# A change to a kernel

A Trainium2 kernel in Tile for eight cores. Each change is traced through the code before it is run; then its result is given, and at the end why.

## The reference

~~~python
import numpy as np
import jax
import jax.numpy as jnp
def _softmax(x, axis=-1):
    return jax.nn.softmax(x, axis=axis)
def _gelu(x):
    return jax.nn.gelu(x, approximate=True)
def _silu(x):
    return jax.nn.silu(x)
def _sigmoid(x):
    return jax.nn.sigmoid(x)
def _layernorm(x, axis=-1, eps=1e-05):
    m = jnp.mean(x, axis=axis, keepdims=True)
    v = jnp.var(x, axis=axis, keepdims=True)
    return (x - m) / jnp.sqrt(v + eps)
def _scatter_add(tgt, idx, src, axis=0):
    return tgt.at[idx].add(src)
def _segment_sum(src, seg, n):
    return jax.ops.segment_sum(src, seg, n)
kernel_name = 'mk_recurrent_d1_jaxref_r8_bebc3c'
def setup_float32(seed: int=0):
    np.random.seed(seed)
    _w = jnp.asarray
    def _L0_attn_setup():
        import jax, jax.numpy as jnp
        import numpy as np
        B, T, D, DF, K = (4, 256, 128, 2, 7)
        H = D * DF
        def _causal_dwconv(v, w, b):
            lhs = v.transpose(0, 2, 1)
            rhs = w[:, None, :]
            y = jax.lax.conv_general_dilated(lhs, rhs, window_strides=(1,), padding=[(w.shape[-1] - 1, 0)], dimension_numbers=('NCH', 'OIH', 'NCH'), feature_group_count=w.shape[0])
            return y.transpose(0, 2, 1) + b
        def _ssm(v, log_decay, mix_w, mix_b):
            decay = jax.nn.sigmoid(log_decay)
            a = jnp.broadcast_to(decay, v.shape)
            def comb(c1, c2):
                a1, b1 = c1
                a2, b2 = c2
                return (a1 * a2, b1 * a2 + b2)
            _, y = jax.lax.associative_scan(comb, (a, v), axis=1)
            return y @ mix_w + mix_b
        key = jax.random.key(0)
        ks = jax.random.split(key, 8)
        sc = 0.02
        return {'x': jax.random.normal(ks[0], (B, T, D), jnp.float32), 'norm_gamma': jnp.ones((D,), jnp.float32), 'norm_beta': jnp.zeros((D,), jnp.float32), 'in_w': jax.random.normal(ks[1], (D, 2 * H), jnp.float32) * sc, 'in_b': jnp.zeros((2 * H,), jnp.float32), 'dw_w': jax.random.normal(ks[2], (H, K), jnp.float32) * sc, 'dw_b': jnp.zeros((H,), jnp.float32), 'log_decay': jax.random.normal(ks[3], (H,), jnp.float32), 'mix_w': jax.random.normal(ks[4], (H, H), jnp.float32) * sc, 'mix_b': jnp.zeros((H,), jnp.float32), 'out_w': jax.random.normal(ks[5], (H, D), jnp.float32) * sc, 'out_b': jnp.zeros((D,), jnp.float32)}
    _L0_attn_in = _L0_attn_setup()
    def _L0_ffn_setup():
        import jax, jax.numpy as jnp
        import numpy as np
        D_MODEL = 128
        HIDDEN = 512
        NUM_EXPERTS = 8
        TOP_K = 2
        DEPTH = 12
        DEPTH_SCALE = 1.0 / np.sqrt(DEPTH)
        key = jax.random.key(0)
        k_x, k_r, k_g, k_u, k_d = jax.random.split(key, 5)
        s_in = 1.0 / np.sqrt(D_MODEL)
        s_hid = 1.0 / np.sqrt(HIDDEN)
        return {'x': jax.random.normal(k_x, (2, 256, D_MODEL), dtype=jnp.float32), 'Wr': jax.random.normal(k_r, (D_MODEL, NUM_EXPERTS), dtype=jnp.float32) * s_in, 'Wg': jax.random.normal(k_g, (NUM_EXPERTS, D_MODEL, HIDDEN), dtype=jnp.float32) * s_in, 'Wu': jax.random.normal(k_u, (NUM_EXPERTS, D_MODEL, HIDDEN), dtype=jnp.float32) * s_in, 'Wd': jax.random.normal(k_d, (NUM_EXPERTS, HIDDEN, D_MODEL), dtype=jnp.float32) * s_hid}
    _L0_ffn_in = _L0_ffn_setup()
    _d = {'L0_attn_x': _L0_attn_in['x'], 'L0_attn_norm_gamma': _L0_attn_in['norm_gamma'], 'L0_attn_norm_beta': _L0_attn_in['norm_beta'], 'L0_attn_in_w': _L0_attn_in['in_w'], 'L0_attn_in_b': _L0_attn_in['in_b'], 'L0_attn_dw_w': _L0_attn_in['dw_w'], 'L0_attn_dw_b': _L0_attn_in['dw_b'], 'L0_attn_log_decay': _L0_attn_in['log_decay'], 'L0_attn_mix_w': _L0_attn_in['mix_w'], 'L0_attn_mix_b': _L0_attn_in['mix_b'], 'L0_attn_out_w': _L0_attn_in['out_w'], 'L0_attn_out_b': _L0_attn_in['out_b'], 'L0_ffn_Wr': _L0_ffn_in['Wr'], 'L0_ffn_Wg': _L0_ffn_in['Wg'], 'L0_ffn_Wu': _L0_ffn_in['Wu'], 'L0_ffn_Wd': _L0_ffn_in['Wd']}
    _x0 = _d['L0_attn_x']
    _d['L0_attn_x'] = jax.random.normal(jax.random.fold_in(jax.random.key(0), 1), (16, 512, 128), dtype=_x0.dtype)
    del _x0
    return _d
def reference_float32(L0_attn_x, L0_attn_norm_gamma, L0_attn_norm_beta, L0_attn_in_w, L0_attn_in_b, L0_attn_dw_w, L0_attn_dw_b, L0_attn_log_decay, L0_attn_mix_w, L0_attn_mix_b, L0_attn_out_w, L0_attn_out_b, L0_ffn_Wr, L0_ffn_Wg, L0_ffn_Wu, L0_ffn_Wd):
    def _L0_attn_ref(x, norm_gamma, norm_beta, in_w, in_b, dw_w, dw_b, log_decay, mix_w, mix_b, out_w, out_b):
        import jax, jax.numpy as jnp
        import numpy as np
        B, T, D, DF, K = (4, 256, 128, 2, 7)
        H = D * DF
        def _causal_dwconv(v, w, b):
            lhs = v.transpose(0, 2, 1)
            rhs = w[:, None, :]
            y = jax.lax.conv_general_dilated(lhs, rhs, window_strides=(1,), padding=[(w.shape[-1] - 1, 0)], dimension_numbers=('NCH', 'OIH', 'NCH'), feature_group_count=w.shape[0])
            return y.transpose(0, 2, 1) + b
        def _ssm(v, log_decay, mix_w, mix_b):
            decay = jax.nn.sigmoid(log_decay)
            a = jnp.broadcast_to(decay, v.shape)
            def comb(c1, c2):
                a1, b1 = c1
                a2, b2 = c2
                return (a1 * a2, b1 * a2 + b2)
            _, y = jax.lax.associative_scan(comb, (a, v), axis=1)
            return y @ mix_w + mix_b
        res = x
        mu = x.mean(-1, keepdims=True)
        var = x.var(-1, keepdims=True)
        xn = (x - mu) * jax.lax.rsqrt(var + 1e-05) * norm_gamma + norm_beta
        u = xn @ in_w + in_b
        g, v = jnp.split(u, 2, axis=-1)
        g = jax.nn.sigmoid(g)
        v = _causal_dwconv(v, dw_w, dw_b) + _ssm(v, log_decay, mix_w, mix_b)
        y = g * v @ out_w + out_b
        return res + y
    def _L0_ffn_ref(x, Wr, Wg, Wu, Wd):
        import jax, jax.numpy as jnp
        import numpy as np
        D_MODEL = 128
        HIDDEN = 512
        NUM_EXPERTS = 8
        TOP_K = 2
        DEPTH = 12
        DEPTH_SCALE = 1.0 / np.sqrt(DEPTH)
        B, T, C = x.shape
        flat_x = x.reshape(-1, C)
        logits = flat_x @ Wr
        top_vals, top_idx = jax.lax.top_k(logits, TOP_K)
        rw = jax.nn.softmax(top_vals.astype(jnp.float32), axis=-1).astype(x.dtype)
        combine = jnp.sum(rw[..., None] * jax.nn.one_hot(top_idx, NUM_EXPERTS, dtype=x.dtype), axis=1)
        g = jnp.einsum('nc,ech->neh', flat_x, Wg)
        u = jnp.einsum('nc,ech->neh', flat_x, Wu)
        h = jax.nn.silu(g) * u
        eo = jnp.einsum('neh,ehc->nec', h, Wd) * DEPTH_SCALE
        out = jnp.einsum('ne,nec->nc', combine, eo)
        return out.reshape(B, T, C)
    x = L0_attn_x
    xn = _layernorm(x, axis=-1)
    s = _L0_attn_ref(xn, L0_attn_norm_gamma, L0_attn_norm_beta, L0_attn_in_w, L0_attn_in_b, L0_attn_dw_w, L0_attn_dw_b, L0_attn_log_decay, L0_attn_mix_w, L0_attn_mix_b, L0_attn_out_w, L0_attn_out_b)
    g = _silu(_L0_ffn_ref(xn, L0_ffn_Wr, L0_ffn_Wg, L0_ffn_Wu, L0_ffn_Wd))
    x = x + s * g
    return x
_drawn_inputs = setup_float32
def setup_float32(seed=0):
    import zlib
    import numpy as np
    out = dict(_drawn_inputs(seed))
    spreads = {'L0_attn_norm_gamma': (1.0, 0.6),
     'L0_attn_norm_beta': (0.0, 0.8),
     'L0_attn_in_b': (0.0, 0.8),
     'L0_attn_dw_b': (0.0, 2.0),
     'L0_attn_mix_b': (0.0, 2.0),
     'L0_attn_out_b': (0.0, 2.0)}
    factors = {'L0_attn_in_w': 8.0,
     'L0_attn_dw_w': 171.409,
     'L0_attn_log_decay': 8.0,
     'L0_attn_mix_w': 8.0,
     'L0_attn_out_w': 8.0}
    for name, (base, spread) in spreads.items():
        noise = np.random.default_rng([zlib.crc32(name.encode()), seed]).standard_normal(out[name].shape)
        drawn = base * np.exp(spread * noise) if base else spread * noise
        out[name] = jnp.asarray(drawn.astype(out[name].dtype))
    for name, factor in factors.items():
        out[name] = (out[name] * factor).astype(out[name].dtype)
    return out
def setup_inputs():
    return {k: jnp.asarray(v).astype(jnp.bfloat16) for k, v in setup_float32(0).items()}
def reference(**inputs):
    out = reference_float32(**{k: v.astype(jnp.float32) for k, v in inputs.items()})
    return jax.tree.map(lambda v: v.astype(jnp.bfloat16), out)
~~~

## The kernel

This version passes the check below.

~~~python
import concourse.bass as bass
import concourse.tile as tile
from concourse import mybir
from concourse.libnrt import get_dma_mask_from_physical, logical_to_physical_core_id, PhysicalAddress
from concourse.masks import make_identity, make_upper_triangular
F32 = mybir.dt.float32
BF = mybir.dt.bfloat16
I32 = mybir.dt.int32
ACT = mybir.ActivationFunctionType
OP = mybir.AluOpType
AX = mybir.AxisListType
ET = mybir.EngineType
NE, HID, T, KC = 8, 512, 512, 7
CAP = 104
EPS = 1e-5
DSCALE = float(1.0 / (12.0 ** 0.5))
def input_shard_spec():
    return {"L0_attn_x": (("core_a", "core_b", "hbm"), None, None)}
def kernel(tc, ins, outs):
    groups = [list(range(8))]
    with (
        tc.sbuf_pool(name="const", bufs=1) as cp,
        tc.sbuf_pool(name="work", bufs=3) as kp,
        tc.psum_pool(name="ps", bufs=1) as pp,
    ):
        recv = cp.tile([128, 16, 512], BF, name="recv")
        with tc.collective(replica_groups=groups, sems=4, shared_outs=[recv[:]]) as cc:
            Kern(tc, ins, outs[0], cc, recv, cp, kp, pp).run()
class Kern:
    def __init__(self, tc, ins, out, cc, recv, cp, kp, pp):
        self.tc, self.nc, self.ins, self.out = tc, tc.nc, ins, out
        self.cc, self.recv, self.cp, self.kp, self.pp = cc, recv, cp, kp, pp
    def t(self, shape, dt, name):
        return self.cp.tile(shape, dt, name=name)
    def bank(self, i):
        return self.PS[:, i, :]
    def bankb(self, i):
        return self.PS[:, i, :].bitcast(BF)[:, 0:512].rearrange("p (n c) -> p n c", n=4)
    def load(self):
        nc, ins, t = self.nc, self.ins, self.t
        S, D = nc.scalar, nc.sync
        self.X = t([128, 8, 128], BF, "X")
        for s in range(2):
            (D if s == 0 else S).dma_start(out=self.X[:, 4 * s : 4 * s + 4, :], in_=ins["L0_attn_x"][s].rearrange("(p n) c -> p n c", n=4))
        def vec(nm, k, eng):
            v = t([128, k], BF, "v_" + nm)
            eng.dma_start(out=v[:], in_=ins["L0_attn_" + nm][:].rearrange("(k p) -> p k", p=128))
            return v
        self.inw = t([128, 512], BF, "inw")
        D.dma_start(out=self.inw[:], in_=ins["L0_attn_in_w"][:, :])
        self.dww = t([128, 2, KC], BF, "dww")
        S.dma_start(out=self.dww[:], in_=ins["L0_attn_dw_w"][:, :].rearrange("(m p) k -> p m k", p=128))
        self.wr = t([128, NE], BF, "wr")
        S.dma_start(out=self.wr[:], in_=ins["L0_ffn_Wr"][:, :])
        self.gam = vec("norm_gamma", 1, D)
        self.bet = vec("norm_beta", 1, D)
        self.inb = vec("in_b", 4, D)
        self.ldc = vec("log_decay", 2, D)
        self.mxw = t([128, 2, 256], BF, "mxw")
        D.dma_start(out=self.mxw[:], in_=ins["L0_attn_mix_w"][:, :].rearrange("(m p) k -> p m k", p=128))
        self.dwb = vec("dw_b", 2, D)
        self.mxb = vec("mix_b", 2, D)
        self.ouw = t([128, 2, 128], BF, "ouw")
        D.dma_start(out=self.ouw[:], in_=ins["L0_attn_out_w"][:, :].rearrange("(m p) k -> p m k", p=128))
        self.oub = t([128, 128], BF, "oub")
        D.dma_start(out=self.oub[:], in_=ins["L0_attn_out_b"][:].partition_broadcast(128))
        self.wg, self.wu, self.wd = [], [], []
        for e in range(NE):
            a, b, d = t([128, HID], BF, f"wg{e}"), t([128, HID], BF, f"wu{e}"), t([128, 4, 128], BF, f"wd{e}")
            D.dma_start(out=a[:], in_=ins["L0_ffn_Wg"][e])
            D.dma_start(out=b[:], in_=ins["L0_ffn_Wu"][e])
            D.dma_start(out=d[:], in_=ins["L0_ffn_Wd"][e].rearrange("(p k) c -> p k c", k=4))
            self.wg.append(a)
            self.wu.append(b)
            self.wd.append(d)
    def consts(self):
        nc, t = self.nc, self.t
        G, V, S = nc.gpsimd, nc.vector, nc.scalar
        self.PS = self.pp.tile([128, 8, 512], F32, name="PS")
        self.zer = t([128, 512], BF, "zer")
        V.memset(self.zer[:], 0.0)
        wm = t([128, 1], F32, "wm")
        V.memset(wm[:], 0.0)
        S.activation(wm[:], wm[:], ACT.Silu)
        self.ones = t([128, 128], BF, "ones")
        V.memset(self.ones[:], 1.0)
        self.ident = t([128, 128], BF, "ident")
        make_identity(nc, self.ident[:])
        self.tie = t([128, NE], F32, "tie")
        G.iota(self.tie[:], [[-1, NE]], base=NE, channel_multiplier=0, allow_small_or_imprecise_dtypes=True)
        self.ltri = t([128, 128], BF, "ltri")
        make_upper_triangular(nc, self.ltri[:], 1.0, diag=False)
        self.iota = t([128, CAP, NE], BF, "iota")
        G.iota(self.iota[:], [[1, CAP], [0, NE]], base=1, channel_multiplier=0, allow_small_or_imprecise_dtypes=True)
        self.accD = t([128, 8, 128], BF, "accD")
        self.st = t([128, 8, 6], F32, "st")
        self.mv = t([128, 8, 2], F32, "mv")
        self.rr = t([128, 2, 8], F32, "rr")
        self.nmr = t([128, 8], F32, "nmr")
        self.xn1 = t([128, 8, 128], BF, "xn1")
        self.xn2 = t([128, 8, 128], BF, "xn2")
        self.xT = t([128, 8, 128], BF, "xT")
        self.sr = t([128, 8, 128], BF, "sr")
        self.xo = t([128, 8, 128], BF, "xo")
        self.G = t([128, 8, CAP, NE], BF, "G")
        self.Gw = t([128, 8, NE, CAP], BF, "Gw")
        self.GT = t([CAP, NE, 8, 128], BF, "GT")
        self.vb = [t([128, 2, T + 8], BF, f"vb{s}") for s in range(2)]
        for s in range(2):
            V.memset(self.vb[s][:, :, 0:8], 0.0)
        self.diag = t([128, 2, KC, 128], BF, "diag")
        self.dwf = t([128, 2, KC], F32, "dwf")
        self.dec = t([128, 2], F32, "dec")
        self.thd = t([128, 2], F32, "thd")
        self.cbias = t([128, 2], F32, "cbias")
        self.inws = t([128, 512], BF, "inws")
        self.ub = t([128, 4], F32, "ub")
        self.ubh = t([128, 2], F32, "ubh")
        self.cs = t([128, NE], F32, "cs")
        self.ouwh = t([128, 2, 128], BF, "ouwh")
    def mix(self, a, b):
        for i in range(max(len(a), len(b))):
            if i < len(a):
                a[i]()
            if i < len(b):
                b[i]()
    def stats(self, s):
        V = self.nc.vector
        r = range(4 * s, 4 * s + 4)
        return [lambda n=n: V.bn_stats(self.st[:, n, :], self.X[:, n, :]) for n in r] + [
            lambda n=n: V.bn_aggr(self.mv[:, n, :], self.st[:, n, :]) for n in r]
    def rstd(self, s):
        V, t = self.nc.vector, self.t
        a = slice(4 * s, 4 * s + 4)
        var = self.mv[:, a, 1]
        ve, y, w = (t([128, 2, 4], F32, f"{k}{s}") for k in ("ve", "ynr", "wnr"))
        L = [
            lambda: V.tensor_scalar(ve[:, 0, :], var, EPS, None, OP.add),
            lambda: V.tensor_scalar(ve[:, 1, :], var, 1.0 + EPS, EPS * EPS, OP.mult, OP.add),
            lambda: V.tensor_scalar(y[:].bitcast(I32), ve[:].bitcast(I32), -0.5, 1596981241.0, OP.mult, OP.add),
        ]
        for it, (ca, cb) in enumerate(((-0.703952253, 1.681914091), (-0.5, 1.5))):
            o = self.rr[:, :, a] if it == 1 else y[:]
            L += [
                lambda ca=ca: V.scalar_tensor_tensor(w[:], y[:], ca, y[:], OP.mult, OP.mult),
                lambda: V.tensor_tensor(w[:], w[:], ve[:], OP.mult),
                lambda cb=cb, o=o: V.scalar_tensor_tensor(o, w[:], cb, y[:], OP.add, OP.mult),
            ]
        return L
    def norm2(self, s):
        V = self.nc.vector
        return [lambda n=n: V.tensor_scalar(self.xn2[:, n, :], self.X[:, n, :], self.mv[:, n, 0:1], self.rr[:, 1, n : n + 1], OP.subtract, OP.mult)
                for n in range(4 * s, 4 * s + 4)]
    def nmr_(self, s):
        a = slice(4 * s, 4 * s + 4)
        self.nc.vector.scalar_tensor_tensor(self.nmr[:, a], self.mv[:, a, 0], -1.0, self.rr[:, 0, a], OP.mult, OP.mult)
    def norm1(self, n):
        self.nc.scalar.activation(self.xn1[:, n, :], self.X[:, n, :], ACT.Identity, bias=self.nmr[:, n : n + 1], scale=self.rr[:, 0, n : n + 1])
    def resid(self, s):
        a = slice(4 * s, 4 * s + 4)
        self.nc.gpsimd.tensor_tensor(self.xo[:, a, :], self.xn1[:, a, :], self.oub[:].unsqueeze(1).to_broadcast([128, 4, 128]), OP.add)
    def raw_t(self, s):
        S, P = self.nc.scalar, self.nc.tensor
        px = self.bankb(s)
        for n in range(4):
            P.transpose(px[:, n, :], self.X[:, 4 * s + n, :], self.ident[:])
        S.copy(self.xT[:, 4 * s : 4 * s + 4, :], px)
    def prep(self):
        V, S, P = self.nc.vector, self.nc.scalar, self.nc.tensor
        ps = self.bank(6)
        for j in range(4):
            P.matmul(ps[:, j : j + 1], self.inw[:, j * 128 : (j + 1) * 128], self.bet[:, 0:1], start=True, stop=True)
        P.matmul(ps[:, 8 : 8 + NE], self.ones[:], self.wr[:], start=True, stop=True)
        S.activation(self.thd[:], self.ldc[:], ACT.Tanh, scale=0.5)
        L = [
            lambda: V.tensor_tensor(self.ub[:], ps[:, 0:4], self.inb[:], OP.add),
            lambda: V.tensor_copy(self.cs[:], ps[:, 8 : 8 + NE]),
            lambda: V.tensor_scalar(self.ubh[:], self.ub[:, 0:2], 0.5, None, OP.mult),
            lambda: V.tensor_scalar(self.dec[:], self.thd[:], 0.5, 0.5, OP.mult, OP.add),
        ]
        return L
    def diags(self, m, eng):
        return [lambda k=k: eng.tensor_scalar(self.diag[:, m, k, :], self.ident[:], self.dwf[:, m, k : k + 1], None, OP.mult) for k in range(KC)]
    def logits(self, s):
        P = self.nc.tensor
        self.plg = self.bank(6)[:, 64:128]
        for n in range(4 * s, 4 * s + 4):
            P.matmul(self.plg[:, n * NE : n * NE + NE], self.xT[:, n, :], self.wr[:], start=True, stop=True)
    def route_tiles(self):
        t = self.t
        sh = self.sh = [128, 8, NE]
        for k in ("lg", "lg2", "eq", "o1", "o2"):
            setattr(self, k, t(sh, F32, k))
        self.A = t(sh, BF, "A")
        self.m1, self.m2, self.q = t([128, 8], F32, "m1"), t([128, 8], F32, "m2"), t([128, 8], F32, "q")
    def route(self, s):
        V = self.nc.vector
        a = slice(4 * s, 4 * s + 4)
        sh = [128, 4, NE]
        tb = self.tie[:].unsqueeze(1).to_broadcast(sh)
        lg, lg2, eq, q = self.lg[:, a, :], self.lg2[:, a, :], self.eq[:, a, :], self.q[:, a]
        plg = self.plg[:, 32 * s : 32 * s + 32].rearrange("p (n e) -> p n e", e=NE)
        def first_max(src, m, oh):
            return [
                lambda: V.tensor_reduce(m, src, AX.X, OP.max),
                lambda: V.tensor_tensor(eq, src, m.unsqueeze(2).to_broadcast(sh), OP.is_equal),
                lambda: V.tensor_tensor(eq, eq, tb, OP.mult),
                lambda: V.tensor_reduce(q, eq, AX.X, OP.max),
                lambda: V.tensor_tensor(oh, tb, q.unsqueeze(2).to_broadcast(sh), OP.is_equal),
            ]
        o1, o2 = self.o1[:, a, :], self.o2[:, a, :]
        return ([
            lambda: V.tensor_tensor(lg, self.mv[:, a, 0].unsqueeze(2).to_broadcast(sh), self.cs[:].unsqueeze(1).to_broadcast(sh), OP.mult),
            lambda: V.tensor_tensor(lg, plg, lg, OP.subtract),
        ] + first_max(lg, self.m1[:, a], o1)
            + [lambda: V.scalar_tensor_tensor(lg2, o1, -3.0e38, lg, OP.mult, OP.add)]
            + first_max(lg2, self.m2[:, a], o2)
            + [lambda: V.tensor_tensor(self.A[:, a, :], o1, o2, OP.add)])
    def place_tiles(self):
        self.pm = self.t(self.sh, BF, "pm")
        self.cw = self.t(self.sh, BF, "cw")
        self.cmx = self.t([128, 2], F32, "cmx")
        self.flag = self.t([1, 1], I32, "flag")
    def place(self, s):
        V, P = self.nc.vector, self.nc.tensor
        a = slice(4 * s, 4 * s + 4)
        A = self.A[:, a, :]
        pos = self.bank(6)[:, 128 + 64 * s : 160 + 64 * s]
        cnt = self.bank(6)[:, 160 + 64 * s : 176 + 64 * s]
        posv = pos.rearrange("p (n e) -> p n e", e=NE)
        P.matmul(pos, self.ltri[:], A.rearrange("p n e -> p (n e)"), start=True, stop=False)
        P.matmul(posv[:, 1::2, :], self.ones[:], A[:, 0::2, :], start=False, stop=True)
        cntv = cnt.rearrange("p (n e) -> p n e", e=NE)
        P.matmul(cntv, self.ones[:], A[:, 0::2, :], start=True, stop=False)
        P.matmul(cntv, self.ones[:], A[:, 1::2, :], start=False, stop=True)
        V.scalar_tensor_tensor(self.pm[:, a, :], posv, 1.0, A, OP.add, OP.mult)
        V.tensor_reduce(self.cmx[:, s : s + 1], cnt, AX.X, OP.max)
        if s:
            V.tensor_scalar(self.flag[:], self.cmx[0:1, 0:1], self.cmx[0:1, 1:2], float(CAP), OP.max, OP.is_gt)
    def weights(self, s):
        S, G, t = self.nc.scalar, self.nc.gpsimd, self.t
        a = slice(4 * s, 4 * s + 4)
        sh = [128, 4, NE]
        df, th, w1, w2 = (t([128, 4], F32, f"{k}{s}") for k in ("df", "thw", "w1_", "w2_"))
        o1, o2 = self.o1[:, a, :], self.o2[:, a, :]
        G.tensor_tensor(df[:], self.m1[:, a], self.m2[:, a], OP.subtract)
        G.tensor_tensor(df[:], df[:], self.rr[:, 0, a], OP.mult)
        S.activation(th[:], df[:], ACT.Tanh, scale=0.5)
        G.tensor_scalar(w1[:], th[:], 0.5, 0.5, OP.mult, OP.add)
        G.tensor_scalar(w2[:], th[:], -0.5, 0.5, OP.mult, OP.add)
        G.tensor_tensor(o1, o1, w1[:].unsqueeze(2).to_broadcast(sh), OP.mult)
        G.tensor_tensor(o2, o2, w2[:].unsqueeze(2).to_broadcast(sh), OP.mult)
        G.tensor_tensor(self.cw[:, a, :], o1, o2, OP.add)
    def trn(self, s):
        S, P, t = self.nc.scalar, self.nc.tensor, self.t
        pt = self.bankb(4)
        for n in range(4):
            P.transpose(pt[:, n, :], self.xn2[:, 4 * s + n, :], self.ident[:])
        xnT = t([128, T], BF, f"xnT{s}")
        S.copy(xnT[:].rearrange("c (p n) -> c p n", n=4), pt.rearrange("c n p -> c p n"))
        return xnT
    def vproj(self, s, xnT):
        S, P = self.nc.scalar, self.nc.tensor
        for m in range(2):
            pv = self.bank(2 + m)
            P.matmul(pv, self.inws[:, 256 + m * 128 : 384 + m * 128], xnT[:], start=True, stop=True)
            S.activation(self.vb[s][:, m, 8:], pv, ACT.Identity, bias=self.ub[:, 2 + m : 3 + m])
    def gproj(self, s, xnT):
        S, P, t = self.nc.scalar, self.nc.tensor, self.t
        tg = t([128, 2, T], BF, f"tg{s}")
        pgs = [self.bank(m) for m in range(2)]
        for m in range(2):
            P.matmul(pgs[m], self.inws[:, m * 128 : 128 + m * 128], xnT[:], start=True, stop=True)
        return tg, [lambda m=m: S.activation(tg[:, m, :], pgs[m], ACT.Tanh, bias=self.ubh[:, m : m + 1], scale=0.5) for m in range(2)]
    def scan(self, s):
        V, t = self.nc.vector, self.t
        sc = t([128, 2, T], BF, f"sc{s}")
        return sc, [lambda m=m: V.tensor_tensor_scan(sc[:, m, :], self.dec[:, m : m + 1].to_broadcast([128, T]), self.vb[s][:, m, 8:], 0.0, OP.mult, OP.add)
                    for m in range(2)]
    def conv(self, s, m, i):
        P = self.nc.tensor
        for k in range(KC):
            P.matmul(self.bank(i), self.diag[:, m, k, :], self.vb[s][:, m, 2 + k : 2 + k + T], start=(k == 0), stop=False)
    def mixin(self, m, i, sc):
        P = self.nc.tensor
        for q in range(2):
            P.matmul(self.bank(i), self.mxw[:, q, m * 128 : m * 128 + 128], sc[:, q, :], start=False, stop=(q == 1))
    def gate(self, m, i, tg, gv):
        self.nc.vector.scalar_tensor_tensor(gv[:, m, :], self.bank(i), self.cbias[:, m : m + 1], tg[:, m, :], OP.add, OP.mult)
    def yproj(self, s, gv, i):
        S, P = self.nc.scalar, self.nc.tensor
        py = self.bank(i)
        a = slice(4 * s, 4 * s + 4)
        P.matmul(py, self.ident[:], self.xo[:, a, :].rearrange("p n c -> p (n c)"), start=True, stop=False)
        for n in range(4):
            for m in range(2):
                P.matmul(py[:, n * 128 : n * 128 + 128], gv[:, m, n:T:4], self.ouwh[:, m, :], start=False, stop=(n == 3 and m == 1))
        S.copy(self.sr[:, a, :], py.rearrange("p (n c) -> p n c", n=4))
    def onehot(self, n):
        V = self.nc.vector
        V.tensor_tensor(self.G[:, n], self.iota[:], self.pm[:, n, :].unsqueeze(1).to_broadcast([128, CAP, NE]), OP.is_equal)
    def wonehot(self, n):
        self.nc.gpsimd.tensor_tensor(self.Gw[:, n], self.G[:, n].rearrange("p j e -> p e j"), self.cw[:, n, :].unsqueeze(2).to_broadcast([128, NE, CAP]), OP.mult)
    def overflow(self):
        tc, nc, t, ins = self.tc, self.nc, self.t, self.ins
        V, S, P, D, G = nc.vector, nc.scalar, nc.tensor, nc.sync, nc.gpsimd
        fv = nc.values_load(self.flag[0:1, 0:1], min_val=0, max_val=1,
                            skip_runtime_bounds_check_because="a comparison writes 0 or 1")
        cwo = t([128, 8, NE], F32, "cwo")
        cwe = t([128, 8], F32, "cwe")
        x1T = t([128, 2, 4, 128], BF, "x1T")
        acc = t([128, 8, 128], F32, "accf")
        hh = t([128, 4, T], BF, "hh")
        sl = t([128, T], BF, "slo")
        a, b, d = t([128, HID], BF, "wgo"), t([128, HID], BF, "wuo"), t([128, 4, 128], BF, "wdo")
        with tc.If(fv > 0, preferred_fallthrough_block=False):
            V.scalar_tensor_tensor(cwo[:], self.pm[:], float(CAP), self.cw[:], OP.is_gt, OP.mult)
            V.memset(acc[:], 0.0)
            for s in range(2):
                p1 = self.bankb(5)
                for n in range(4):
                    P.transpose(p1[:, n, :], self.xn1[:, 4 * s + n, :], self.ident[:])
                V.tensor_copy(x1T[:, s], p1)
            with tc.For_i(0, NE) as e:
                D.dma_start(out=a[:], in_=ins["L0_ffn_Wg"][bass.ds(e, 1)].rearrange("o c h -> c (o h)"))
                D.dma_start(out=b[:], in_=ins["L0_ffn_Wu"][bass.ds(e, 1)].rearrange("o c h -> c (o h)"))
                D.dma_start(out=d[:], in_=ins["L0_ffn_Wd"][bass.ds(e, 1)].rearrange("o (p k) c -> p (o k) c", k=4))
                V.tensor_copy(cwe[:], cwo[:, :, bass.ds(e, 1)].rearrange("p n o -> p (n o)"))
                for s in range(2):
                    xr = x1T[:, s].rearrange("c n p -> c (n p)")
                    for k in range(4):
                        pg, pu = self.bank(2 * (k % 2)), self.bank(2 * (k % 2) + 1)
                        P.matmul(pg[:], a[:, k:HID:4], xr, start=True, stop=True)
                        P.matmul(pu[:], b[:, k:HID:4], xr, start=True, stop=True)
                        S.activation(sl[:], pg[:], ACT.Silu)
                        V.tensor_tensor(hh[:, k, :], pu[:], sl[:], OP.mult)
                    pe = self.bank(4)
                    for n in range(4):
                        for k in range(4):
                            P.matmul(pe[:, n * 128 : n * 128 + 128], hh[:, k, n * 128 : n * 128 + 128], d[:, k, :], start=(k == 0), stop=(k == 3))
                    for n in range(4):
                        q = 4 * s + n
                        V.scalar_tensor_tensor(acc[:, q, :], pe[:, n * 128 : n * 128 + 128], cwe[:, q : q + 1], acc[:, q, :], OP.mult, OP.add)
            V.tensor_copy(self.accD[:], acc[:])
    def gather(self, i):
        S, P = self.nc.scalar, self.nc.tensor
        p, e = divmod(i, NE)
        px = self.bank(4)[:, 0:CAP]
        for j in range(2):
            n = 2 * p + j
            P.matmul(px, self.xn1[:, n, :], self.G[:, n, :, e], start=(j == 0), stop=(j == 1))
        self.xg[i] = self.kp.tile([128, CAP], BF, name="xg")
        S.copy(self.xg[i][:], px)
    def up(self, i):
        V, S, P = self.nc.vector, self.nc.scalar, self.nc.tensor
        e = i % NE
        b = 2 * ((i + 1) % 2)
        xg = self.xg.pop(i)
        pg, pu = self.bank(b)[:, 0 : 4 * CAP], self.bank(b + 1)[:, 0 : 4 * CAP]
        for ps, w in ((pg, self.wg[e]), (pu, self.wu[e])):
            for k in range(4):
                P.matmul(ps[:, k * CAP : k * CAP + CAP], w[:, k:HID:4], xg[:], start=True, stop=True)
        sl = self.kp.tile([128, 4 * CAP], BF, name="sl")
        S.activation(sl[:], pg, ACT.Silu)
        h = self.h[i] = self.kp.tile([128, 4 * CAP], BF, name="h")
        V.tensor_tensor(h[:], pu, sl[:], OP.mult)
    def down(self, i):
        S, P = self.nc.scalar, self.nc.tensor
        h = self.h.pop(i)
        pe = self.bank(7)[0:CAP, 0:128]
        for k in range(4):
            P.matmul(pe, h[:, k * CAP : k * CAP + CAP], self.wd[i % NE][:, k, :], start=(k == 0), stop=(k == 3))
        self.eo[i] = self.kp.tile([CAP, 128], BF, name="eo", bufs=6)
        S.copy(self.eo[i][:], pe)
    def gt(self, i):
        V, P = self.nc.vector, self.nc.tensor
        p, e = divmod(i, NE)
        n0 = 2 * p
        pt = self.bankb(5)
        for j in range(2):
            for r in range(2):
                P.transpose(pt[0:CAP, 2 * j + r, :], self.Gw[:, n0 + r, e + j, :], self.ident[:])
        V.tensor_copy(self.GT[:, e : e + 2, n0 : n0 + 2, :], pt[0:CAP].rearrange("p (j i) c -> p j i c", j=2))
    def scatter(self, i):
        P = self.nc.tensor
        p, e = divmod(i, NE)
        n0 = 2 * p
        acc = self.bank(6)[:, 256 * (p % 2) : 256 * (p % 2) + 256]
        if e == 0:
            P.matmul(acc, self.ident[:], self.zer[:, 0:256], start=True, stop=False)
        if e == NE - 1:
            P.matmul(acc, self.ident[:], self.accD[:, n0 : n0 + 2, :].rearrange("p n c -> p (n c)"), start=False, stop=False)
        eo = self.eo.pop(i)
        for r in range(2):
            P.matmul(acc[:, r * 128 : r * 128 + 128], self.GT[:, e, n0 + r, :], eo[:], start=False, stop=(e == NE - 1 and r == 1))
    def fin_a(self, p):
        acc = self.bank(6)[:, 256 * (p % 2) : 256 * (p % 2) + 256]
        self.sg[p] = self.t([128, 2, 128], BF, f"sg{p}")
        self.nc.scalar.activation(self.sg[p][:], acc.rearrange("p (n c) -> p n c", n=2), ACT.Silu, scale=DSCALE)
    def fin_b(self, p):
        V = self.nc.vector
        a = slice(2 * p, 2 * p + 2)
        o = self.o[p] = self.t([128, 2, 128], BF, f"o{p}")
        V.tensor_tensor(o[:], self.sr[:, a, :], self.sg[p][:], OP.mult)
        V.tensor_tensor(o[:], o[:], self.X[:, a, :], OP.add)
    def send(self, o, n0, n1, idx, last):
        tc, nc, cc, recv, out = self.tc, self.nc, self.cc, self.recv, self.out
        s, a, b = n0 // 4, n0 % 4, (n1 - 1) % 4 + 1
        eng = [ET.Pool, ET.SP] + ([ET.Activation] if last else [])
        for arm in tc.SwitchCoreId(eng):
            me = arm.logical % 8
            base = arm.logical - me
            phys0 = logical_to_physical_core_id(base, arm.node_id_4)
            if me:
                p0 = PhysicalAddress.from_phys(phys0 % 128, node_id=arm.node_id_4)
                cc.remote_dma(
                    recv[:, 2 * me + s, a * 128 : b * 128],
                    o[:].rearrange("p n c -> p (n c)"),
                    remote_sem=cc.sems[idx],
                    pid=p0.pnc,
                    routing_id=p0.rid,
                    dma_engine_mask=get_dma_mask_from_physical(int(arm) % 128, phys0 % 128),
                )
            else:
                ov = out[:, :, :].rearrange("q (p n) c -> p q n c", n=4)
                nc.sync.dma_start(out=ov[:, s, a:b, :], in_=o[:])
                if idx == 0:
                    cc.wait_entry_barrier(synchronizes=[recv[:]])
                inc = 0
                for r in range(1, 8):
                    pr = logical_to_physical_core_id(base + r, arm.node_id_4) % 128
                    inc += bin(get_dma_mask_from_physical(pr, phys0 % 128)).count("1")
                cc.wait_inc(cc.sems[idx], inc, acquire=[recv[:]])
                for eng, r0, r1 in ((nc.sync, 1, 5), (nc.scalar if last else nc.sync, 5, 8)):
                    eng.dma_start(
                        out=ov[:, 2 * r0 + s : 2 * r1 + s - 1 : 2, a:b, :],
                        in_=recv[:, 2 * r0 + s : 2 * r1 + s - 1 : 2, a * 128 : b * 128].rearrange("p q (n c) -> p q n c", c=128))
    def run(self):
        with self.tc.manual_schedule(engines={ET.PE, ET.Activation, ET.DVE, ET.Pool}):
            self.go()
    def go(self):
        V, G = self.nc.vector, self.nc.gpsimd
        def each(L):
            for f in L:
                f()
        self.load()
        self.consts()
        self.route_tiles()
        self.place_tiles()
        self.xg, self.h, self.eo, self.sg, self.o = {}, {}, {}, {}, {}
        self.warm(8)
        G.memset(self.accD[:], 0.0)
        G.tensor_copy(self.dwf[:], self.dww[:])
        gamf = self.t([128, 1], F32, "gamf")
        self.nc.scalar.copy(gamf[:], self.gam[:])
        self.nc.scalar.activation(self.inws[:], self.inw[:], ACT.Identity, scale=gamf[:, 0:1])
        each(self.stats(0))
        self.raw_t(0)
        self.raw_t(1)
        pre = self.prep()
        each(self.rstd(0))
        each(self.norm2(0))
        each(pre)
        self.nmr_(0)
        each(self.diags(0, G))
        self.warm(3)
        x0 = self.trn(0)
        self.logits(0)
        self.logits(1)
        self.warm(2)
        self.vproj(0, x0)
        tg0, ft0 = self.gproj(0, x0)
        each(ft0)
        self.conv(0, 0, 7)
        self.mix(self.route(0), self.stats(1) + self.rstd(1))
        each(self.norm2(1))
        each(self.diags(1, V))
        G.tensor_tensor(self.cbias[:], self.dwb[:], self.mxb[:], OP.add)
        self.weights(0)
        self.norm1(0)
        self.norm1(1)
        self.place(0)
        x1 = self.trn(1)
        self.conv(0, 1, 5)
        for n in range(2):
            self.onehot(n)
            self.wonehot(n)
        self.gather(0)
        self.vproj(1, x1)
        tg1, ft1 = self.gproj(1, x1)
        sc0, f_sc0 = self.scan(0)
        sc1, f_sc1 = self.scan(1)
        gv0, gv1 = (self.t([128, 2, T], BF, f"gv{s}") for s in range(2))
        f_sc0[0]()
        V.tensor_scalar(tg0[:], tg0[:], 1.0, None, OP.add)
        rt1 = self.route(1)
        hooks = {i: [] for i in range(40)}
        def at(i, *f):
            hooks[i] += f
        def plus1(m):
            G.tensor_scalar(tg1[:, m, :], tg1[:, m, :], 1.0, None, OP.add)
        def wo(n):
            return [lambda: self.onehot(n), lambda: self.wonehot(n)]
        at(0, f_sc0[1], ft1[0], ft1[1])
        at(1, lambda: self.mixin(0, 7, sc0), lambda: self.mixin(1, 5, sc0), lambda: self.gate(0, 7, tg0, gv0), *rt1[:3],
           lambda: G.tensor_scalar(self.ouwh[:], self.ouw[:], 0.5, None, OP.mult), lambda: self.norm1(2), lambda: self.norm1(3), lambda: self.resid(0))
        at(2, lambda: self.gate(1, 5, tg0, gv0), *rt1[3:7])
        at(3, lambda: self.yproj(0, gv0, 5), *rt1[7:11])
        at(4, *rt1[11:], lambda: self.place(1), lambda: self.nmr_(1))
        at(5, lambda: self.weights(1), *wo(2), *wo(3))
        at(6, self.overflow, f_sc1[0], lambda: plus1(0), lambda: plus1(1))
        at(7, f_sc1[1], *[lambda n=n: self.norm1(n) for n in range(4, 8)])
        at(8, lambda: self.resid(1))
        at(9, lambda: self.conv(1, 0, 5), lambda: self.mixin(0, 5, sc1), lambda: self.gate(0, 5, tg1, gv1))
        at(11, lambda: self.conv(1, 1, 5), lambda: self.mixin(1, 5, sc1), lambda: self.gate(1, 5, tg1, gv1))
        at(13, lambda: self.yproj(1, gv1, 5))
        at(8, *wo(4))
        at(10, *wo(5))
        at(12, *wo(6))
        at(14, *wo(7))
        N = 4 * NE
        lag = lambda i: 5 if i < NE else 2
        done = 0
        for i in range(N + 2):
            if i + 1 < N:
                self.gather(i + 1)
            if i < N:
                self.up(i)
            each(hooks[i])
            if i < N and i % 2 == 0 and i >= NE:
                self.gt(i)
            if i in (4, 5, 6, 7):
                self.gt(2 * (i - 4))
            while done < N and done + lag(done) <= i and done in self.eo:
                self.scatter(done)
                if done % NE == NE - 1:
                    p = done // NE
                    if p < 3:
                        at(i + 1, lambda p=p: self.fin_a(p))
                        at(i + 2, lambda p=p: self.fin_b(p))
                        at(i + 3, lambda p=p: self.send(self.o[p], 2 * p, 2 * p + 2, p, False))
                done += 1
            if 0 <= i - 1 < N:
                self.down(i - 1)
        while done < N:
            self.scatter(done)
            done += 1
        self.fin_a(3)
        self.fin_b(3)
        self.send(self.o[3], 6, 8, 3, True)
    def warm(self, n):
        for _ in range(n):
            self.nc.tensor.matmul(self.bank(3), self.zer[:, 0:128], self.zer[:], start=True, stop=True)
~~~

## The check

Each version is built for the chip and then run in the instruction-level simulator with its race detector on. The run must end, and the outputs must be finite and agree with the reference within bounds. A version can fail by a data race, a semaphore race, a deadlock, NaN or inf, wrong values, a read of memory that it has not written, or a refusal by the build. The simulator fills memory that was never written with NaN and refuses most reads of bytes that still belong to an earlier tile. Tile gives a tile its slot at its first write; tiles of one tag take their slots in the order in which the code first writes them, while other ready work may be reordered; a deadlock over slots is found when the kernel is built.

## Change 1, to the kernel above

~~~diff
--- before.py
+++ after.py
@@ -167,7 +167,7 @@
         S.copy(self.xT[:, 4 * s : 4 * s + 4, :], px)
     def prep(self):
         V, S, P = self.nc.vector, self.nc.scalar, self.nc.tensor
-        ps = self.bank(6)
+        ps = self.bank(7)
         for j in range(4):
             P.matmul(ps[:, j : j + 1], self.inw[:, j * 128 : (j + 1) * 128], self.bet[:, 0:1], start=True, stop=True)
         P.matmul(ps[:, 8 : 8 + NE], self.ones[:], self.wr[:], start=True, stop=True)
@@ -180,10 +180,12 @@
         ]
         return L
     def diags(self, m, eng):
+        if eng is self.nc.scalar:
+            return [lambda k=k: eng.activation(self.diag[:, m, k, :], self.ident[:], ACT.Identity, scale=self.dwf[:, m, k : k + 1]) for k in range(KC)]
         return [lambda k=k: eng.tensor_scalar(self.diag[:, m, k, :], self.ident[:], self.dwf[:, m, k : k + 1], None, OP.mult) for k in range(KC)]
     def logits(self, s):
         P = self.nc.tensor
-        self.plg = self.bank(6)[:, 64:128]
+        self.plg = self.bank(7)[:, 64:128]
         for n in range(4 * s, 4 * s + 4):
             P.matmul(self.plg[:, n * NE : n * NE + NE], self.xT[:, n, :], self.wr[:], start=True, stop=True)
     def route_tiles(self):
@@ -225,8 +227,8 @@
         V, P = self.nc.vector, self.nc.tensor
         a = slice(4 * s, 4 * s + 4)
         A = self.A[:, a, :]
-        pos = self.bank(6)[:, 128 + 64 * s : 160 + 64 * s]
-        cnt = self.bank(6)[:, 160 + 64 * s : 176 + 64 * s]
+        b = self.bank(5 if s else 7)
+        pos, cnt = b[:, 128:160], b[:, 160:176]
         posv = pos.rearrange("p (n e) -> p n e", e=NE)
         P.matmul(pos, self.ltri[:], A.rearrange("p n e -> p (n e)"), start=True, stop=False)
         P.matmul(posv[:, 1::2, :], self.ones[:], A[:, 0::2, :], start=False, stop=True)
@@ -262,16 +264,12 @@
     def vproj(self, s, xnT):
         S, P = self.nc.scalar, self.nc.tensor
         for m in range(2):
-            pv = self.bank(2 + m)
-            P.matmul(pv, self.inws[:, 256 + m * 128 : 384 + m * 128], xnT[:], start=True, stop=True)
-            S.activation(self.vb[s][:, m, 8:], pv, ACT.Identity, bias=self.ub[:, 2 + m : 3 + m])
-    def gproj(self, s, xnT):
-        S, P, t = self.nc.scalar, self.nc.tensor, self.t
-        tg = t([128, 2, T], BF, f"tg{s}")
-        pgs = [self.bank(m) for m in range(2)]
-        for m in range(2):
-            P.matmul(pgs[m], self.inws[:, m * 128 : 128 + m * 128], xnT[:], start=True, stop=True)
-        return tg, [lambda m=m: S.activation(tg[:, m, :], pgs[m], ACT.Tanh, bias=self.ubh[:, m : m + 1], scale=0.5) for m in range(2)]
+            P.matmul(self.bank(2 + m), self.inws[:, 256 + m * 128 : 384 + m * 128], xnT[:], start=True, stop=True)
+        return [lambda m=m: S.activation(self.vb[s][:, m, 8:], self.bank(2 + m), ACT.Identity, bias=self.ub[:, 2 + m : 3 + m]) for m in range(2)]
+    def gproj(self, m, xnT, tg, i):
+        S, P = self.nc.scalar, self.nc.tensor
+        P.matmul(self.bank(i), self.inws[:, m * 128 : 128 + m * 128], xnT[:], start=True, stop=True)
+        return lambda: S.activation(tg[:, m, :], self.bank(i), ACT.Tanh, bias=self.ubh[:, m : m + 1], scale=0.5)
     def scan(self, s):
         V, t = self.nc.vector, self.t
         sc = t([128, 2, T], BF, f"sc{s}")
@@ -295,7 +293,7 @@
         for n in range(4):
             for m in range(2):
                 P.matmul(py[:, n * 128 : n * 128 + 128], gv[:, m, n:T:4], self.ouwh[:, m, :], start=False, stop=(n == 3 and m == 1))
-        S.copy(self.sr[:, a, :], py.rearrange("p (n c) -> p n c", n=4))
+        return lambda: S.copy(self.sr[:, a, :], py.rearrange("p (n c) -> p n c", n=4))
     def onehot(self, n):
         V = self.nc.vector
         V.tensor_tensor(self.G[:, n], self.iota[:], self.pm[:, n, :].unsqueeze(1).to_broadcast([128, CAP, NE]), OP.is_equal)
@@ -354,7 +352,7 @@
     def up(self, i):
         V, S, P = self.nc.vector, self.nc.scalar, self.nc.tensor
         e = i % NE
-        b = 2 * ((i + 1) % 2)
+        b = 2 * (i % 2)
         xg = self.xg.pop(i)
         pg, pu = self.bank(b)[:, 0 : 4 * CAP], self.bank(b + 1)[:, 0 : 4 * CAP]
         for ps, w in ((pg, self.wg[e]), (pu, self.wu[e])):
@@ -373,14 +371,14 @@
         self.eo[i] = self.kp.tile([CAP, 128], BF, name="eo", bufs=6)
         S.copy(self.eo[i][:], pe)
     def gt(self, i):
-        V, P = self.nc.vector, self.nc.tensor
+        S, V, P = self.nc.scalar, self.nc.vector, self.nc.tensor
         p, e = divmod(i, NE)
         n0 = 2 * p
         pt = self.bankb(5)
         for j in range(2):
             for r in range(2):
                 P.transpose(pt[0:CAP, 2 * j + r, :], self.Gw[:, n0 + r, e + j, :], self.ident[:])
-        V.tensor_copy(self.GT[:, e : e + 2, n0 : n0 + 2, :], pt[0:CAP].rearrange("p (j i) c -> p j i c", j=2))
+        (S.copy if p == 0 else V.tensor_copy)(self.GT[:, e : e + 2, n0 : n0 + 2, :], pt[0:CAP].rearrange("p (j i) c -> p j i c", j=2))
     def scatter(self, i):
         P = self.nc.tensor
         p, e = divmod(i, NE)
@@ -463,82 +461,107 @@
         each(pre)
         self.nmr_(0)
         each(self.diags(0, G))
+        dg1 = self.diags(1, self.nc.scalar)
+        each(dg1[:3])
         self.warm(3)
         x0 = self.trn(0)
         self.logits(0)
         self.logits(1)
         self.warm(2)
-        self.vproj(0, x0)
-        tg0, ft0 = self.gproj(0, x0)
-        each(ft0)
-        self.conv(0, 0, 7)
+        tg0, tg1 = (self.t([128, 2, T], BF, f"tg{s}") for s in range(2))
+        gv0, gv1 = (self.t([128, 2, T], BF, f"gv{s}") for s in range(2))
+        each(self.vproj(0, x0))
+        each([self.gproj(m, x0, tg0, m) for m in range(2)])
+        each(dg1[3:])
+        self.conv(0, 0, 6)
         self.mix(self.route(0), self.stats(1) + self.rstd(1))
-        each(self.norm2(1))
-        each(self.diags(1, V))
-        G.tensor_tensor(self.cbias[:], self.dwb[:], self.mxb[:], OP.add)
         self.weights(0)
         self.norm1(0)
         self.norm1(1)
         self.place(0)
+        each(self.norm2(1))
+        self.conv(0, 1, 5)
         x1 = self.trn(1)
-        self.conv(0, 1, 5)
+        vb1 = self.vproj(1, x1)
         for n in range(2):
             self.onehot(n)
             self.wonehot(n)
+        G.tensor_tensor(self.cbias[:], self.dwb[:], self.mxb[:], OP.add)
+        G.tensor_scalar(self.ouwh[:], self.ouw[:], 0.5, None, OP.mult)
         self.gather(0)
-        self.vproj(1, x1)
-        tg1, ft1 = self.gproj(1, x1)
+        each(vb1)
         sc0, f_sc0 = self.scan(0)
         sc1, f_sc1 = self.scan(1)
-        gv0, gv1 = (self.t([128, 2, T], BF, f"gv{s}") for s in range(2))
-        f_sc0[0]()
-        V.tensor_scalar(tg0[:], tg0[:], 1.0, None, OP.add)
         rt1 = self.route(1)
         hooks = {i: [] for i in range(40)}
         def at(i, *f):
             hooks[i] += f
-        def plus1(m):
-            G.tensor_scalar(tg1[:, m, :], tg1[:, m, :], 1.0, None, OP.add)
+        def late(i, f):
+            def g():
+                r = f()
+                hooks[i + 1].insert(0, r)
+            at(i, g)
+        def plus1(tg):
+            return lambda: V.tensor_scalar(tg[:], tg[:], 1.0, None, OP.add)
         def wo(n):
             return [lambda: self.onehot(n), lambda: self.wonehot(n)]
-        at(0, f_sc0[1], ft1[0], ft1[1])
-        at(1, lambda: self.mixin(0, 7, sc0), lambda: self.mixin(1, 5, sc0), lambda: self.gate(0, 7, tg0, gv0), *rt1[:3],
-           lambda: G.tensor_scalar(self.ouwh[:], self.ouw[:], 0.5, None, OP.mult), lambda: self.norm1(2), lambda: self.norm1(3), lambda: self.resid(0))
-        at(2, lambda: self.gate(1, 5, tg0, gv0), *rt1[3:7])
-        at(3, lambda: self.yproj(0, gv0, 5), *rt1[7:11])
-        at(4, *rt1[11:], lambda: self.place(1), lambda: self.nmr_(1))
-        at(5, lambda: self.weights(1), *wo(2), *wo(3))
-        at(6, self.overflow, f_sc1[0], lambda: plus1(0), lambda: plus1(1))
-        at(7, f_sc1[1], *[lambda n=n: self.norm1(n) for n in range(4, 8)])
-        at(8, lambda: self.resid(1))
-        at(9, lambda: self.conv(1, 0, 5), lambda: self.mixin(0, 5, sc1), lambda: self.gate(0, 5, tg1, gv1))
-        at(11, lambda: self.conv(1, 1, 5), lambda: self.mixin(1, 5, sc1), lambda: self.gate(1, 5, tg1, gv1))
-        at(13, lambda: self.yproj(1, gv1, 5))
-        at(8, *wo(4))
-        at(10, *wo(5))
-        at(12, *wo(6))
-        at(14, *wo(7))
+        def n1(n):
+            return lambda: self.norm1(n)
+        def conv1(m):
+            def g():
+                self.conv(1, m, 5)
+                self.mixin(m, 5, sc1)
+                return lambda: self.gate(m, 5, tg1, gv1)
+            return g
+        def gp1(m):
+            return lambda: self.gproj(m, x1, tg1, 5)
+        at(0, f_sc0[0], n1(2))
+        at(1, f_sc0[1], n1(3))
+        at(2, lambda: self.mixin(0, 6, sc0), lambda: self.mixin(1, 5, sc0), plus1(tg0), lambda: self.resid(0))
+        at(3, lambda: self.gate(0, 6, tg0, gv0))
+        at(4, lambda: self.gate(1, 5, tg0, gv0))
+        at(5, *wo(2))
+        late(5, lambda: self.yproj(0, gv0, 6))
+        at(6, *wo(3))
+        at(7, lambda: self.nmr_(1), *rt1[:3], n1(4))
+        at(8, *rt1[3:6], n1(5))
+        late(9, gp1(0))
+        at(9, *rt1[6:9], n1(6))
+        at(10, *rt1[9:12], f_sc1[0], n1(7))
+        at(11, *rt1[12:], lambda: self.place(1), lambda: self.weights(1))
+        at(12, *wo(4), self.overflow)
+        late(13, gp1(1))
+        at(13, *wo(5))
+        at(14, f_sc1[1])
+        late(15, conv1(0))
+        at(15, plus1(tg1), lambda: self.resid(1))
+        late(17, conv1(1))
+        late(19, lambda: self.yproj(1, gv1, 5))
+        at(18, *wo(6))
+        at(20, *wo(7))
         N = 4 * NE
-        lag = lambda i: 5 if i < NE else 2
+        lag = lambda i: 6 if i < NE else 2
         done = 0
         for i in range(N + 2):
             if i + 1 < N:
                 self.gather(i + 1)
             if i < N:
                 self.up(i)
-            each(hooks[i])
-            if i < N and i % 2 == 0 and i >= NE:
+            for f in hooks[i]:
+                f()
+            if i in (5, 6, 7):
+                self.gt(2 * (i - 5))
+            if i == NE:
+                self.gt(6)
+            if NE <= i < N and i % 2 == 0:
                 self.gt(i)
-            if i in (4, 5, 6, 7):
-                self.gt(2 * (i - 4))
             while done < N and done + lag(done) <= i and done in self.eo:
                 self.scatter(done)
-                if done % NE == NE - 1:
+                if done % NE == NE - 1 and done < N - 1:
                     p = done // NE
-                    if p < 3:
-                        at(i + 1, lambda p=p: self.fin_a(p))
-                        at(i + 2, lambda p=p: self.fin_b(p))
-                        at(i + 3, lambda p=p: self.send(self.o[p], 2 * p, 2 * p + 2, p, False))
+                    at(i + 1, lambda p=p: self.fin_a(p))
+                    at(i + 9 if p < 2 else i + 2, lambda p=p: self.fin_b(p))
+                    at(i + 10 if p < 2 else i + 3, lambda p=p: self.send(self.o[p], 2 * p, 2 * p + 2, p, False))
                 done += 1
             if 0 <= i - 1 < N:
                 self.down(i - 1)
~~~

### Trace

1. Hunks in diff order.
 - `prep`: `ps` moves from bank 6 to bank 7, columns 0:16.
 - `diags`: a scalar-engine form that uses `activation` with a per-partition scale.
 - `logits`: `self.plg` becomes `self.bank(7)[:, 64:128]`.
 - `place`: `pos` and `cnt` go to columns 128:176, in bank 7 for s=0 and bank 5 for s=1.
 - `vproj` returns its evacuations, `gproj` takes one m and a bank, and `yproj` returns its copy.
 - `up`: bank parity flips.
 - `gt`: the scalar engine copies for p=0.
 - `go`: conv(0,0) moves to bank 6, hooks are rescheduled, `late` is added, `lag` is 6 for the first eight, and `fin_b`/`send` are delayed.

2. `prep` in bank 7. Four matmuls write columns 0:4 and one writes 8:16, each start and stop. The readers are the first two lambdas of `pre`, run by `each(pre)` before `self.logits(0)`. Nothing accumulates, so a later start that clears bank bits costs no data. Closed by `each(pre)`.

3. `diags(1, self.nc.scalar)`. The operands are `ident` (bf16, SBUF), a [128,1] fp32 scale from `dwf`, and a bf16 output in SBUF. The Trainium skill's ScalarE page gives func(scale * in + bias) with per-partition pointer operands, so the form is legal. `dwf` is written by `G.tensor_copy(self.dwf[:], self.dww[:])` earlier. All seven k exist before `self.conv(0, 1, 5)`: three before trn(0), four after gproj.

4. Bank 6 early life. `self.conv(0, 0, 6)` opens a group that closes with mixin(0,6) in hook 2. Does anything start in bank 6 meanwhile? prep, logits and place have all left it, and scatter(0) waits for i=6. The gate reads it in hook 3. yproj(0) writes it in hook 5, and its copy is inserted first in hooks[6], ahead of scatter(0) in that trip. The bank is handed over in order.

5. Bank 5. conv(0,1) opens it, mixin closes it in hook 2, and the gate reads it in hook 4. gt(0) comes at i=5, gt(2) at 6, gt(4) at 7, gt(6) and gt(8) at 8. gproj(0) writes in hook 9 and its tanh is first in hook 10, before gt(10). place(1) sits in hook 11, between gt(10) and gt(12). gproj(1) runs in hook 13 and drains first in hook 14. conv1(0) runs in 15 with its gate first in 16, conv1(1) in 17 and 18, yproj(1) in 19 and 20. gt(16), gt(18) and gt(20) follow the hooks of their trips. No overlap.

6. Banks 0 to 3. up(0) takes 0,1 after both gproj(0) tanhs, and up(1) takes 2,3 after `each(vb1)`. The overflow in hook 12 follows up(12), whose silu and product are issued, and uses 5, 0–3 and 4, none holding pending data. It writes `accD` before scatter(7) at i=13.

7. `eo` has bufs=6 with lag 6. down(j) runs at the end of trip j+1. At i=6 scatter(0) runs with 0..4 live, then down(5) leaves 1..5. At i=13 entries 7..11 are live and all five are scattered. The peak is five, within six slots.

8. G and Gw order. gather(8) at i=7 needs blocks 2,3, made in hooks 5 and 6. gather(16) at i=15 needs 4,5 from hooks 12 and 13, after place(1) in 11. gather(24) at i=23 needs 6,7 from hooks 18 and 20. The matching `xn1` blocks come from hooks 0, 1 and 7 to 10. Closed.

9. Bank 7 after the move: who else writes it while logits must survive? Logits for both s are computed before the loop, into columns 64:96 (s=0) and 96:128 (s=1). route(0) runs before the loop, so the first half is consumed in time. place(0) uses 128:176, disjoint from them, and its starts clear bits but keep data.

10. For s=1, `rt1 = self.route(1)` only builds closures. The PSUM read is the second, `V.tensor_tensor(lg, plg, lg, OP.subtract)`, with plg = columns 96:128 of bank 7. It is issued from `at(7, lambda: self.nmr_(1), *rt1[:3], n1(4))`, so in trip 7.

11. `down` still has `pe = self.bank(7)[0:CAP, 0:128]`, which is partitions 0..103 and columns 0..127. Trip 1 ends with down(0), trip 2 with down(1), and trip 6 with down(5). All precede hook 7. Its first matmul has start=(k == 0), which the skill's PSUM page gives as an overwrite of the addressed elements. Columns 96:128 on 104 partitions therefore hold expert outputs when route(1) reads them.

12. Can the order rescue it? PE follows the written order, and Tile orders the DVE read after the earlier writes, so the stale read is properly synchronised: no race, simply other data. In the old code the logits lay in bank 6 and rt1[:3] ran in hook 1, ahead of scatter's first use; that separation is gone.

13. Consequence. For s=1, rows on partitions 0..103 get "logits" that are a down-projection of some s=0 tokens, minus mean times cs. These are finite, so top-two selection still yields valid one-hots, and `pm`, counts and weights stay finite. Any overflow is served by the If branch. The bytes were written, in the same `PS` tile, so neither an unwritten read nor a foreign-tile refusal applies. About 81% of the second sequence's tokens on each core go to wrong experts with wrong weights.

14. Sends. scatter(7) at 13 puts fin_b(0) at 22 and send at 23; scatter(15) at 17 gives 26 and 27; scatter(23) at 25 gives 27 and 28. Indices 0,1,2,3 stay in order, and 28 is below 34 trips. No hang there.

15. Weighing: one certain fault, on every schedule: down(0..5) overwrite the second sequence's logits in bank 7 before route(1) reads them. The gate silu(ffn) multiplies the whole branch s, so the error is far from rounding size. The forecast is finite but wrong output.

Verdict before the run: it gives wrong values (chance of passing: 3 in 100).

### Result

The version gave wrong values.

~~~text
AssertionError: relative error 6.461667e-01 > 2e-2
assert 0.6461666927497449 < 0.02
~~~

## Trying a fix

Step 11 found it: the relative error 6.461667e-01, against the bound 2e-2, fits `down(0)` to `down(5)` replacing the s=1 logits in bank 7. `self.plg` needs columns outside 0:128 and outside `place(0)`'s 128:176; 256:320 leaves the new schedule intact.

~~~diff
--- before.py
+++ after.py
@@ -186,5 +186,5 @@
     def logits(self, s):
         P = self.nc.tensor
-        self.plg = self.bank(7)[:, 64:128]
+        self.plg = self.bank(7)[:, 256:320]
         for n in range(4 * s, 4 * s + 4):
             P.matmul(self.plg[:, n * NE : n * NE + NE], self.xT[:, n, :], self.wr[:], start=True, stop=True)
~~~

No other bank 7 writer after `logits` reaches columns 256:320. Starts in `place(0)` and `down` clear written-bits there but keep the data, and each logits matmul is complete in itself. The read in hook 7 shares the bank with `down`, which Tile orders across engines. No tile grows. The remaining risk is a second wrong value hidden by the first; the recounted order of banks 5 and 6, `eo` and the sends shows none. Chance of passing: 93 in 100.

The patched version passed the check.

The pass confirms that the overwrite of columns 96:128 was the failing fault and that no second fault trips the check; the patched version was not run on a chip. The patch cures it by address alone and gives up no overlap and no part of the change. "`self.plg` needs columns outside 0:128" is too wide: only the s=1 half does, since `route(0)` reads its half first. Moving `pe` in `down` to columns 256:384 would serve too.

## Why change 1 failed

The rule is the code's own address overlap: a PSUM result that waits for its reader needs bytes that no other instruction writes in between. The Trainium skill's PSUM page adds that a first matmul overwrites what it addresses, while its start clears only written-bits in the rest of the bank. Before the change, logits sat in bank 6 and `*rt1[:3]` ran in hook 1, before the first `scatter` at trip 5.

On a chip. The failing version would be harmed too: ordered instructions read replaced data (not run).

The trace in hindsight. Steps 10 and 11 decided it. Step 13 says that about 81% of the second sequence's tokens "go to wrong experts with wrong weights"; the code shows that 104 of 128 partitions read replaced logits, and some rows may still pick a right expert by chance. Its "down-projection of some s=0 tokens" holds only for the filled slots of expert 5 in blocks 0 and 1: a slot past the count gathers no token, so `down(5)` leaves zeros there and the logits are only minus mean times `cs`. The other numbers recount: `eo` peaks at five of six slots, and the sends of p = 0, 1, 2 fall in trips 23, 27 and 28. The result fits step 12. The patched version leaves the bank orders, hooks and sends of steps 4 to 8 and 14 unchanged, so those closings stand in the simulator.

To carry over. When a change moves a small PSUM result into a bank that another routine also writes, list each write to those columns and partitions between its matmul and its last read, trip by trip through the hooks.
